# A change to a kernel

A Trainium2 kernel in raw Bass. Each change is traced through the code before it is run; then its result is given, and at the end why.

## The inputs

From the reference program:

~~~python
kernel_name = 'mk_adj_ffn_d1_adj_r2_7d1583'
~~~

The reference program's inputs, by name, type and shape:

~~~text
x: float32 [2048, 256]
adj: int32 [2048, 2048]
nodemask: int32 [2048]
L0_gnn_h_target: float32 [2048, 256]
L0_gnn_ln1_scale: float32 [256]
L0_gnn_ln1_bias: float32 [256]
L0_gnn_Wq: float32 [256, 256]
L0_gnn_bq: float32 [256]
L0_gnn_Wk: float32 [256, 256]
L0_gnn_bk: float32 [256]
L0_gnn_Wv: float32 [256, 256]
L0_gnn_bv: float32 [256]
L0_gnn_Wo: float32 [256, 256]
L0_gnn_bo: float32 [256]
L0_gnn_ln2_scale: float32 [256]
L0_gnn_ln2_bias: float32 [256]
L0_gnn_W1: float32 [256, 1024]
L0_gnn_W2: float32 [1024, 256]
L0_ffn_gate_w: float32 [8, 256]
L0_ffn_w1: float32 [8, 256, 1024]
L0_ffn_b1: float32 [8, 1024]
L0_ffn_w2: float32 [8, 1024, 256]
L0_ffn_b2: float32 [8, 256]
~~~

## The kernel

This version passes the check below. Parts that the changes do not touch are left out, as marked.

~~~python
from contextlib import ExitStack
import concourse.bass as bass
import concourse.mybir as mybir
F32 = mybir.dt.float32
F16 = mybir.dt.float16
BF16 = mybir.dt.bfloat16
I32 = mybir.dt.int32
ALU = mybir.AluOpType
ACT = mybir.ActivationFunctionType
AX_X = mybir.AxisListType.X
P = 128
EPS = 1e-5
BIG = 1e30
AHEAD_QK = 3
RING = 4
UNITS = 16
def evacuated_by(k, g):
    return "act" if g in (0, 2) or (g == 1 and k % 4 == 0) else "dve"
def evac_count(engine, it, k, g):
    four = {"act": 9, "dve": 7}[engine]
    within = sum(evacuated_by(kk, gg) == engine
                 for kk in range(k % 4 + 1) for gg in range(4) if (kk, gg) <= (k % 4, g))
    return it * (four * UNITS // 4) + (k // 4) * four + within
def wait(eng, sem, value):
    if not isinstance(value, int) or value > 0:
        eng.wait_ge(sem, value)
def peeled(eng, n):
    def run(body):
        body(0)
        with eng.Fori(1, n) as i:
            body(i)
    return run
def hold(eng, sem, value, passed):
    wait(eng, sem, value)
    eng.sem_inc(passed, 1)
def build(nc, x, adj, nodemask, h_target, ln1_scale, ln1_bias, Wq, bq, Wk, bk, Wv, bv, Wo, bo,
          ln2_scale, ln2_bias, W1, W2, gate_w, w1, b1, w2, b2, out):
    N, D = x.shape
    H, HD = 8, D // 8
    NT = N // P
    ND = D // P
    F = W1.shape[1]
    NF = F // P
    E, NFE = w1.shape[0], w1.shape[2] // P
    CAP = -(-5 * N // (4 * E))
    SLOTS = E * CAP
    ROWS = [P, P, CAP - 2 * P]
    NG = 4
    GT = NT // NG
    GW = GT * P
    ROUNDS = NT * H // UNITS
    HG = 4
    SCALE = 1.0 / float(HD) ** 0.5
    FAR = float(1 << 20)
    assert GW == 512 and NT == 16 and 4 * HD == P and UNITS == 2 * H
    slots_in = nc.dram_tensor("slots_in", (SLOTS, D), F32, kind="Internal").ap()
    slots_out = nc.dram_tensor("slots_out", (SLOTS, D), F32, kind="Internal").ap()
    with ExitStack() as ctx:
        def sb(name, shape, dt=F32):
            return ctx.enter_context(nc.sbuf_tensor(name, shape, dt))
        def sem(name):
            return ctx.enter_context(nc.semaphore(name))
        ps = ctx.enter_context(nc.psum_tensor("ps", [P, 8, 512], F32))
        xn = sb("xn", [P, NT, D])
# ... lines 65 to 68 left out
        wqkvo = sb("wqkvo", [P, 4, ND, D])
# ... lines 70 to 73 left out
        ident = sb("ident", [P, P])
        fold = sb("fold", [P, HD])
        before = sb("before", [P, P])
# ... lines 77 to 99 left out
        def view(arena, at, words, dt=F32):
            a = arena[:, at:at + words]
            return a if dt == F32 else a.bitcast(dt)
# ... lines 103 to 114 left out
        ctxT = view(keys_q_arena, 6144, 1024).rearrange("p (k n) -> p k n", k=ND)
# ... lines 116 to 125 left out
        chosen_in, chosen_out = (view(work, 1824 + 8 * i, 8).rearrange("p (t k) -> p t k", t=GT) for i in range(2))
        chunk_sel, sel_before = (view(work, 1840 + 8 * i, 8) for i in range(2))
        top, total, inv = (view(work, 1856 + 16 * i, 16) for i in range(3))
        weight = [view(work, 1904 + 16 * i, 16) for i in range(2)]
# ... lines 130 to 138 left out
        eout = [view(keys_q_arena, 9856 + 768 * i, 768).rearrange("p (j d) -> p j d", j=3) for i in range(2)]
        got = [xn, ht]
        x_in = [sem(f"x_in{g}") for g in range(NG)]
        ht_in = [sem(f"ht_in{g}") for g in range(NG)]
        w_in, small_in, rows_in, mask_row_in, mask_row_ready, zero_done = map(
            sem, ("w_in", "small_in", "rows_in", "mask_row_in", "mask_row_ready", "zero_done"))
        consts, gp_step, zeros_set = map(sem, ("consts", "gp_step", "zeros_set"))
        ln_step, sqrt_done = sem("ln_step"), sem("sqrt_done")
        prep_dve, prep_pe = sem("prep_dve"), sem("prep_pe")
        norm_step, residual_step = sem("norm_step"), sem("residual_step")
        turned1, turned1_out, proj_psum, f_out, hi_out, lo_out = map(
            sem, ("turned1", "turned1_out", "proj_psum", "f_out", "hi_out", "lo_out"))
        v_psum, v_out = sem("v_psum"), sem("v_out")
        stacked = [sem(f"stacked{hq}") for hq in range(4)]
        adj_in, mask_ready, mask_used = sem("adj_in"), sem("mask_ready"), sem("mask_used")
        scores, masked = sem("scores"), sem("masked")
        exp_done, turned = sem("exp_done"), sem("turned")
        pool_passed, dve_passed = sem("pool_passed"), sem("dve_passed")
        evac = {"act": sem("evac_act"), "dve": sem("evac_dve")}
        pv_done, part_out, folded = sem("pv_done"), sem("part_out"), sem("folded")
        rinv_done, ctx_ready = sem("rinv_done"), sem("ctx_ready")
        w1_in, w2_in, x2_in = sem("w1_in"), sem("w2_in"), sem("x2_in")
        cxT_psum, cxT_out, wo_psum, attn_step, u_ready = map(
            sem, ("cxT_psum", "cxT_out", "wo_psum", "attn_step", "u_ready"))
        uT_psum, uT_out, h_psum, h_out, y_psum, y_out, xn3_ready = map(
            sem, ("uT_psum", "uT_out", "h_psum", "h_out", "y_psum", "y_out", "xn3_ready"))
        n3T_psum, n3T_out, gate_psum, gate_out = map(sem, ("n3T_psum", "n3T_out", "gate_psum", "gate_out"))
        ln2_step, ln3_step, sqrt2, sqrt3 = map(sem, ("ln2_step", "ln3_step", "sqrt2", "sqrt3"))
        rank_step, sel_ready, pos_psum, pos_out, slot_step = map(
            sem, ("rank_step", "sel_ready", "pos_psum", "pos_out", "slot_step"))
        weight_step, gate_exp = sem("weight_step"), sem("gate_exp")
        routed, scattered = sem("routed"), sem("scattered")
        ew_in, xin_in, b2_in, eo_stored = ([sem(f"{name}{i}") for i in range(2)]
                                           for name in ("ew_in", "xin_in", "b2_in", "eo_stored"))
        xinT_psum, xinT_out, eh_psum, eh_out, eo_psum, eo_out, b1_ready = map(
            sem, ("xinT_psum", "xinT_out", "eh_psum", "eh_out", "eo_psum", "eo_out", "b1_ready"))
        gathered = [sem(f"gathered{g}") for g in range(NG)]
        mixed, mix_step, stored = sem("mixed"), sem("mix_step"), sem("stored")
        def moments(v, n, st, base, ln_step=ln_step):
            m, a, b, ve, r = mean[:, 0:n], tmpa[:, 0:n], tmpb[:, 0:n], vare[:, 0:n], rstd[:, 0:n]
            v.tensor_tensor(m, st[:, :, 1], st[:, :, 4], ALU.add).then_inc(ln_step, 1)
            v.tensor_tensor(a, st[:, :, 1], st[:, :, 4], ALU.subtract).then_inc(ln_step, 1)
            v.tensor_tensor(b, st[:, :, 2], st[:, :, 5], ALU.add).then_inc(ln_step, 1)
            v.wait_ge(ln_step, base + 3)
            v.tensor_scalar(m, m, 0.5, None, ALU.mult).then_inc(ln_step, 1)
            v.scalar_tensor_tensor(out=ve, in0=a, scalar=0.25, in1=a, op0=ALU.mult, op1=ALU.mult).then_inc(ln_step, 1)
            v.wait_ge(ln_step, base + 5)
            v.scalar_tensor_tensor(out=a, in0=b, scalar=1.0 / D, in1=ve, op0=ALU.mult, op1=ALU.add).then_inc(ln_step, 1)
            v.wait_ge(ln_step, base + 6)
            v.tensor_scalar(ve, a, EPS, None, ALU.add).then_inc(ln_step, 1)
# ... lines 189 to 201 left out
        LN_STEPS = 12
        LN_CHUNK = GT + LN_STEPS
        A_STEPS = 10
        RANK_STEPS, SLOT_STEPS = 5, 13
        STACKS = 16 * 4 * 4
        NORM1 = NT + LN_STEPS
        def rounds(eng, body, n=ROUNDS):
            body(0, True, False)
            with eng.Fori(1, n - 1) as it:
                body(it, False, False)
            body(n - 1, False, True)
        block = ctx.enter_context(nc.Block())
        @block.sync
        def _(sp):
            def load_tiles(dst, src, arrived, g):
                sp.dma_start(dst[:, g * GT:(g + 1) * GT, :],
                             src[g * GW:(g + 1) * GW, :].rearrange("(j p) d -> p j d", p=P)).then_inc(arrived[g], 16)
            for g in range(NG):
                load_tiles(ht, h_target, ht_in, g)
# ... lines 221 to 225 left out
            for i, w in enumerate((Wq, Wk, Wv, Wo)):
                sp.dma_start(wqkvo[:, i, :, :], w.rearrange("(k p) n -> p k n", p=P)).then_inc(w_in, 16)
            for g in range(NG):
                load_tiles(xn, x, x_in, g)
            sp.dma_start(mask_row.bitcast(I32), nodemask.partition_broadcast(P)).then_inc(mask_row_in, 16)
            for i, r in enumerate((ln1_scale, ln1_bias, bv, bo, ln2_scale, ln2_bias)):
# ... lines 232 to 239 left out
            def stack(dst, parts, hq, tokens):
                for slot, part in enumerate(parts):
                    sp.dma_start(dst[HD * slot:HD * (slot + 1), hq:H:4, tokens],
                                 split[part][HD * hq:HD * (hq + 1), :, tokens]).then_inc(stacked[hq], 16)
            for n in range(4):
                dst, parts = ((qst, (0, 0, 1, 1)), (kst, (2, 3, 2, 3)))[n // 2]
                tokens = slice((n % 2) * N // 2, (n % 2 + 1) * N // 2)
                sp.wait_ge(lo_out, 2 * ND * (n + 1))
                for hq in range(4):
                    for slot, part in enumerate(parts):
                        sp.dma_start(dst[HD * slot:HD * (slot + 1), hq:H:4, tokens],
                                     split[part][HD * hq:HD * (hq + 1), :, tokens]).then_inc(stacked[hq], 16)
            sp.dma_start(w1_sb[:, :, :], W1.rearrange("(k p) n -> p k n", p=P)).then_inc(w1_in, 16)
            with sp.Fori(2, NT) as t:
                sp.wait_ge(mask_ready, t)
                sp.dma_start(adj_sb[:, :], adj[bass.ds(t * P, P), :]).then_inc(adj_in, 16)
            sp.wait_ge(ctx_ready, NT)
            sp.dma_start(x2[:, :, :], x.rearrange("(t p) d -> p t d", p=P)).then_inc(x2_in, 16)
            sp.dma_start(w2_sb[:, :, :], W2.rearrange("(k p) n -> p k n", p=P)).then_inc(w2_in, 16)
            def load_weights(e, i):
                sp.dma_start(ew1[i], w1[bass.ds(e, 1), :, :].rearrange("e (k p) f -> p (e k) f", p=P)).then_inc(ew_in[i], 16)
                sp.dma_start(ew2[i], w2[bass.ds(e, 1), :, :].rearrange("e (k p) f -> p (e k) f", p=P)).then_inc(ew_in[i], 16)
                sp.dma_start(b2_row[i], b2[bass.ds(e, 1), :].rearrange("e d -> (e d)").partition_broadcast(P)).then_inc(b2_in[i], 16)
            def load_rows(e, i):
                sp.dma_start(xin[i][:, 0:2, :],
                             slots_in[bass.ds(e * CAP, 2 * P), :].rearrange("(j p) d -> p j d", p=P)).then_inc(xin_in[i], 16)
                sp.dma_start(xin[i][0:ROWS[2], 2, :],
                             slots_in[bass.ds(e * CAP + 2 * P, ROWS[2]), :]).then_inc(xin_in[i], 16)
            load_weights(0, 0)
            load_weights(1, 1)
            sp.wait_ge(scattered, 16 * 2 * NT)
            load_rows(0, 0)
            load_rows(1, 1)
            def store_rows(e, i):
                sp.dma_start(slots_out[bass.ds(e * CAP, 2 * P), :].rearrange("(j p) d -> p j d", p=P),
                             eout[i][:, 0:2, :]).then_inc(eo_stored[i], 16)
                sp.dma_start(slots_out[bass.ds(e * CAP + 2 * P, ROWS[2]), :],
                             eout[i][0:ROWS[2], 2, :]).then_inc(eo_stored[i], 16)
            with sp.Fori(1, E // 2) as pair:
                for i in range(2):
                    sp.wait_ge(eo_out, 4 * pair + 2 * i - 2)
                    load_weights(pair * 2 + i, i)
                    load_rows(pair * 2 + i, i)
                    store_rows(pair * 2 + i - 2, i)
            for i in range(2):
                sp.wait_ge(eo_out, 2 * (E - 2 + i + 1))
                store_rows(E - 2 + i, i)
            with sp.Fori(0, NG) as g:
                sp.wait_ge(mixed, GT * g + GT)
                sp.dma_start(out[bass.ds(g * GW, GW), :].rearrange("(j p) d -> p j d", p=P),
                             x2[:, bass.ds(g * GT, GT), :]).then_inc(stored, 16)
            sp.wait_ge(stored, 16 * NG)
        @block.gpsimd
        def _(pool):
            pool.memset(mask_sb[1][:, :], 0.0).then_inc(zeros_set, 1)
            for k in range(2):
                pool.memset(choice[:, k, :], float(k)).then_inc(consts, 1)
            pool.memset(ident[:, :], 0.0).then_inc(gp_step, 1)
            pool.memset(fold[:, :], 0.0).then_inc(gp_step, 1)
            pool.memset(before[:, :], 1.0).then_inc(gp_step, 1)
# ... lines 300 to 303 left out
            pool.wait_ge(gp_step, 4)
            pool.affine_select(out=ident[:, :], in_=ident[:, :], compare_op=ALU.not_equal, fill=1.0,
                               base=0, pattern=[[-1, P]], channel_multiplier=1).then_inc(consts, 1)
            pool.affine_select(out=before[:, :], in_=before[:, :], compare_op=ALU.is_gt, fill=0.0,
# ... lines 308 to 334 left out
            with pool.Fori(1, NT // 2) as pair:
                for m in range(2):
                    pool.wait_ge(adj_in, 32 * pair + 16 * m + 16)
                    hold(pool, mask_used, 2 * pair + m - 1, pool_passed)
                    pool.tensor_scalar(mask_sb[m][:, :], adj_sb[:, :], 0.0, BIG, ALU.is_equal, ALU.mult)\
# ... lines 340 to 357 left out
        def _(act):
            def first_root(i):
                act.wait_ge(ln_step, i * NORM1 + NT + 7)
                act.activation(sdev[:, 0:NT], vare[:, 0:NT], ACT.Sqrt).then_inc(sqrt_done, 1)
            def turned_group(n):
                act.wait_ge(turned1, n + 1)
                for c in range(ND):
                    act.activation(turned_c[n % 2][:, c, :], ps[:, 2 * (n % 2) + c, :], ACT.Identity,
                                   scale=cols[:, 2, c:c + 1], bias=cols[:, 3, c:c + 1]).then_inc(turned1_out, 1)
            def high_parts(n):
                g, of_keys = n % NG, n // NG
                act.wait_ge(f_out, n + 1)
                for c in range(ND):
                    bias = cols[:, 1 if of_keys else 4, c:c + 1]
                    act.activation(split[2 * of_keys][:, c, g * GW:(g + 1) * GW], masked_c[n % 2][:, c, :],
                                   ACT.Identity, bias=bias).then_inc(hi_out, 1)
# ... lines 374 to 389 left out
            def exponentials(it, k, half):
                n, s = it * UNITS + k, k % UNITS
                if half == 0:
                    wait(act, masked, 2 * n + 2)
                    if s % H == 0:
                        wait(act, ctx_ready, it * 2 + k // H - 1)
                part = logits[s % RING][:, half * 1024:(half + 1) * 1024]
                act.activation(part, part, ACT.Exp, bias=least[:, 1, s:s + 1], scale=-1.0,
                               accum_out=rowsum[:, half, s:s + 1]).then_inc(exp_done, 1)
            def copy_out(it, k, g):
                n = it * UNITS + k
                if g == 0:
                    wait(act, pv_done, n - 1)
                wait(act, turned, 4 * n + g + 1)
                act.activation(probsT[k % 2][:, g * 512:(g + 1) * 512], ps[:, 4 + g % 2, :], ACT.Copy)\
                   .then_inc(evac["act"], 1)
            def partial_contexts(it, k):
                G = it * (UNITS // HG) + (k - 5) // HG
                wait(act, pv_done, G * HG + HG)
                wait(act, folded, G)
                act.activation(ctx_part, ps[:, 6, :], ACT.Copy).then_inc(part_out, 1)
            def act_round(it, first, last):
                for k in range(UNITS):
                    if k % HG == 1 and not (first and k < 5):
                        partial_contexts(it, k)
                    for g in range(4):
                        if evacuated_by(k, g) == "act":
                            copy_out(it, k, g)
                        if g % 2 == 1 and not (last and k + 2 >= UNITS):
                            exponentials(it, k + 2, g // 2)
            for k in range(2):
                for half in range(2):
                    exponentials(0, k, half)
            for hq in range(4):
                act.wait_ge(stacked[hq], STACKS)
            rounds(act, act_round)
            partial_contexts(ROUNDS, 1)
            def turned_contexts(c):
                act.wait_ge(cxT_psum, c + 1)
                act.activation(ctxT[:, :, :], ps[:, 0:2, :], ACT.Copy).then_inc(cxT_out, 1)
            def root_of_norm(c, ln_step, root):
                act.wait_ge(ln_step, c * LN_CHUNK + GT + 7)
                act.activation(sdev[:, 0:GT], vare[:, 0:GT], ACT.Sqrt).then_inc(root, 1)
            def turned_norm3(c):
                act.wait_ge(n3T_psum, c + 1)
                act.activation(xn3T[:, :, :], ps[:, 0:2, :], ACT.Copy).then_inc(n3T_out, 1)
            turned_contexts(0)
            root_of_norm(0, ln2_step, sqrt2)
            for c in range(NG):
                act.wait_ge(uT_psum, c + 1)
                act.activation(uT[:, :, :], ps[:, 0:2, :], ACT.Copy).then_inc(uT_out, 1)
                for f in range(NF):
                    act.wait_ge(h_psum, c * NF + f + 1)
                    act.activation(hid[:, f, :], ps[:, 4 + (f + 2) % 4, :], ACT.Gelu_apprx_tanh).then_inc(h_out, 1)
                    if f == 1 and c:
                        root_of_norm(c - 1, ln3_step, sqrt3)
                    if f == 3 and c < NG - 1:
                        turned_contexts(c + 1)
                if c:
                    turned_norm3(c - 1)
                if c < NG - 1:
                    root_of_norm(c + 1, ln2_step, sqrt2)
            root_of_norm(NG - 1, ln3_step, sqrt3)
            turned_norm3(NG - 1)
            act.wait_ge(weight_step, 2)
            act.activation(ex, z, ACT.Exp).then_inc(gate_exp, 1)
            with act.Fori(0, E // 2) as pair:
                for i in range(2):
                    act.wait_ge(xinT_psum, pair * 2 + i + 1)
                    act.activation(xinT[:, :, :], ps[:, 0:2, 0:CAP], ACT.Copy).then_inc(xinT_out, 1)
                    act.wait_ge(b1_ready, pair * 2 + i + 1)
                    for f in range(NFE):
                        act.wait_ge(eh_psum, (pair * 2 + i) * NFE + f + 1)
                        act.activation(ehid[i][:, f, :], ps[:, 2 + f % 4, 0:CAP], ACT.Gelu,
                                       bias=b1_e[i][:, f:f + 1]).then_inc(eh_out, 1)
        @block.vector
        def _(v):
            def row_stats(rows, arrived, count):
                for t in range(NT):
                    if arrived and t % GT == 0:
                        v.wait_ge(arrived[t // GT], 16)
                    v.bn_stats(stats[:, t, :], rows[:, t, :]).then_inc(ln_step, 1)
                v.wait_ge(ln_step, count + NT)
            def norm_rows(rows, g):
                for t in range(g * GT, (g + 1) * GT):
                    v.tensor_scalar(rows[:, t, :], rows[:, t, :], mean[:, t:t + 1], rstd[:, t:t + 1],
                                    ALU.subtract, ALU.mult).then_inc(norm_step, 1)
            def mask_group(n):
                g, bank = n % NG, 4 if n >= NG else 4 + 2 * (n % 2)
                if n == 0:
                    v.wait_ge(mask_row_ready, 1)
                v.wait_ge(proj_psum, n + 1)
                wait(v, lo_out, ND * (n - 1))
                v.tensor_tensor(masked_c[n % 2], ps[:, bank:bank + 2, :],
                                mask_row[:, g * GW:(g + 1) * GW].unsqueeze(1).broadcast_to((P, ND, GW)),
                                ALU.mult).then_inc(f_out, 1)
            def low_parts(n):
                g, of_keys = n % NG, n // NG
                v.wait_ge(f_out, n + 1)
                v.wait_ge(hi_out, ND * n + ND)
                for c in range(ND):
                    bias = cols[:, 1 if of_keys else 4, c:c + 1]
                    v.scalar_tensor_tensor(out=split[2 * of_keys + 1][:, c, g * GW:(g + 1) * GW],
                                           in0=masked_c[n % 2][:, c, :], scalar=bias,
                                           in1=split[2 * of_keys][:, c, g * GW:(g + 1) * GW],
                                           op0=ALU.add, op1=ALU.subtract).then_inc(lo_out, 1)
            def masked_values(g):
                v.wait_ge(v_psum, g + 1)
                for j in range(GT):
                    t = g * GT + j
                    v.scalar_tensor_tensor(out=vals[:, t, :], in0=ps[:, 6 + j // 2, (j % 2) * D:(j % 2 + 1) * D],
                                           scalar=nmask[:, t:t + 1], in1=rows_sb[:, 2, :],
                                           op0=ALU.mult, op1=ALU.add).then_inc(v_out, 1)
# ... lines 503 to 516 left out
            v.wait_ge(w_in, 16 * 4)
            v.tensor_scalar(wqkvo[:, 0, :, :], wqkvo[:, 0, :, :], -SCALE, None, ALU.mult).then_inc(prep_dve, 1)
            row_stats(xn, x_in, NORM1)
            v.wait_ge(norm_step, NT)
# ... lines 521 to 545 left out
            def mask_and_reduce(it, k, half):
                n, s = it * UNITS + k, k % UNITS
                if half == 0:
                    wait(v, turned, 4 * (n - RING) + 4)
                    if s % H == 0:
                        wait(v, mask_ready, it * 2 + k // H + 1)
                else:
                    wait(v, masked, 2 * n + 1)
                hold(v, scores, 2 * n + half + 1, dve_passed)
                view3 = (lambda a: a[:, half * 1024:(half + 1) * 1024].rearrange("p (b n) -> p b n", b=2))
                v.tensor_tensor_reduce(
                    out=view3(logits[s % RING]), in0=ps[:, 2 * half:2 * half + 2, :],
                    in1=view3(mask_sb[s // H]), scale=1.0, scalar=3.0e38 if half == 0 else least[:, 0, s:s + 1],
                    op0=ALU.add, op1=ALU.min, accum_out=least[:, half, s:s + 1]).then_inc(masked, 1)
            def copy_out(it, k, g):
                n = it * UNITS + k
                wait(v, pv_done, n - 1)
                wait(v, turned, 4 * n + g + 1)
                v.tensor_copy(probsT[k % 2][:, g * 512:(g + 1) * 512], ps[:, 4 + g % 2, :]).then_inc(evac["dve"], 1)
            def normalise(it, k):
                t, par = it * 2 + (k - 11) // H, ((k - 11) // H) % 2
                wait(v, folded, 2 * t + 2)
                wait(v, exp_done, 2 * (8 * t + 8))
                v.tensor_tensor(rows2[:, par, :], rowsum[:, 0, par * H:par * H + H],
                                rowsum[:, 1, par * H:par * H + H], ALU.add).then_inc(rinv_done, 1)
                wait(v, rinv_done, 2 * t + 1)
                v.reciprocal(rinv[:, par, :], rows2[:, par, :]).then_inc(rinv_done, 1)
                wait(v, rinv_done, 2 * t + 2)
                dst = xn[:, bass.ds(t, 1), :] if not isinstance(t, int) else xn[:, t:t + 1, :]
                v.tensor_tensor(dst.rearrange("p a (h d) -> p (a h) d", h=H),
                                ps[:, 7, 0:D].rearrange("p (h d) -> p h d", h=H),
                                rinv[:, par, :].unsqueeze(2).broadcast_to((P, H, HD)), ALU.mult).then_inc(ctx_ready, 1)
            def dve_round(it, first, last):
                for k in range(UNITS):
                    ahead = not (last and k + AHEAD_QK >= UNITS)
                    for half in range(2):
                        if evacuated_by(k, 2 * half + 1) == "dve":
                            copy_out(it, k, 2 * half + 1)
                        if ahead:
                            mask_and_reduce(it, k + AHEAD_QK, half)
                    if (k + AHEAD_QK) % H == H - 1 and ahead:
                        wait(v, masked, 2 * (it * UNITS + k + AHEAD_QK) + 2)
                        v.sem_inc(mask_used, 1)
                    if k % H == 3 and not (first and k < 11):
                        normalise(it, k)
            for k in range(AHEAD_QK):
                if k == 2:
                    for hq in range(4):
                        v.wait_ge(stacked[hq], STACKS)
                for half in range(2):
                    mask_and_reduce(0, k, half)
            rounds(v, dve_round)
            normalise(ROUNDS, 3)
            v.memset(sel_before, 0.0).then_inc(slot_step, 1)
            row = lambda i: rows_sb[:, i, :].unsqueeze(1).broadcast_to((P, GT, D))
            tiles = lambda c: slice(c * GT, (c + 1) * GT)
            def attention_residual(c):
                step, base = c * A_STEPS, c * LN_CHUNK
                nm = nmask[:, tiles(c)].unsqueeze(2).broadcast_to((P, GT, D))
                wait(v, attn_step, step)
                v.wait_ge(wo_psum, c + 1)
                v.tensor_tensor(u_c, ps[:, 2:4, :].rearrange("p b (j d) -> p (b j) d", j=2), row(3), ALU.add)\
                    .then_inc(attn_step, 1)
                v.wait_ge(attn_step, step + 1)
                v.tensor_tensor(u_c, u_c, nm, ALU.mult).then_inc(attn_step, 1)
                v.wait_ge(attn_step, step + 2)
                v.tensor_tensor(u_c, u_c, ht[:, tiles(c), :], ALU.add).then_inc(attn_step, 1)
                v.wait_ge(attn_step, step + 3)
                for j in range(GT):
                    v.bn_stats(stats[:, j, :], u_c[:, j, :]).then_inc(ln2_step, 1)
                v.wait_ge(ln2_step, base + GT)
                moments(v, GT, stats[:, 0:GT, :], base + GT, ln2_step)
                inverse_root(v, GT, base + GT, sqrt2, c + 1, ln2_step)
                for j in range(GT):
                    v.tensor_scalar(u_c[:, j, :], u_c[:, j, :], mean[:, j:j + 1], rstd[:, j:j + 1],
                                    ALU.subtract, ALU.mult).then_inc(attn_step, 1)
                v.wait_ge(attn_step, step + 7)
                v.tensor_tensor(u_c, u_c, row(4), ALU.mult).then_inc(attn_step, 1)
                v.wait_ge(attn_step, step + 8)
                v.tensor_tensor(u_c, u_c, row(5), ALU.add).then_inc(attn_step, 1)
                v.wait_ge(attn_step, step + 9)
                v.tensor_tensor(u_c, u_c, nm, ALU.mult).then_inc(u_ready, 1)
                if c == 0:
                    v.wait_ge(x2_in, 16)
                v.wait_ge(u_ready, c + 1)
                v.tensor_tensor(x2[:, tiles(c), :], x2[:, tiles(c), :], u_c, ALU.add).then_inc(attn_step, 1)
            def ffn_residual(c):
                base = c * LN_CHUNK
                v.wait_ge(attn_step, (c + 1) * A_STEPS)
                v.wait_ge(y_psum, c + 1)
                v.tensor_tensor(x2[:, tiles(c), :], ps[:, 4:6, :].rearrange("p b (j d) -> p (b j) d", j=2),
                                x2[:, tiles(c), :], ALU.add).then_inc(y_out, 1)
                v.wait_ge(y_out, c + 1)
                for j in range(GT):
                    v.bn_stats(stats[:, j, :], x2[:, c * GT + j, :]).then_inc(ln3_step, 1)
                v.wait_ge(ln3_step, base + GT)
                moments(v, GT, stats[:, 0:GT, :], base + GT, ln3_step)
                inverse_root(v, GT, base + GT, sqrt3, c + 1, ln3_step)
                for j in range(GT):
                    v.tensor_scalar(vals[:, c * GT + j, :], x2[:, c * GT + j, :], mean[:, j:j + 1],
                                    rstd[:, j:j + 1], ALU.subtract, ALU.mult).then_inc(xn3_ready, 1)
# ... lines 647 to 664 left out
            def choose_slots(c):
# ... lines 666 to 669 left out
                v.wait_ge(pos_psum, c + 1)
                v.tensor_copy(p, ps[:, 3, 0:GT * E].rearrange("p (j e) -> p j e", j=GT)).then_inc(pos_out, 1)
                v.wait_ge(pos_out, c + 1)
                v.tensor_scalar(from_slot, p, float(CAP - 1), None, ALU.min).then_inc(slot_step, 1)
                v.tensor_scalar(over, p, float(CAP), FAR, ALU.is_ge, ALU.mult).then_inc(slot_step, 1)
                v.tensor_tensor(to_slot, p, start, ALU.add).then_inc(slot_step, 1)
                v.tensor_tensor(pick, per_choice(rank[:, tiles(c), :]), choice[:, :, :].unsqueeze(1).broadcast_to((P, GT, 2, E)),
                                ALU.is_equal).then_inc(slot_step, 1)
                v.tensor_reduce(chunk_sel, sel[:, tiles(c), :].rearrange("p t e -> p e t"), AX_X, ALU.add)\
                    .then_inc(slot_step, 1)
                v.wait_ge(slot_step, step + 5)
                v.tensor_tensor(from_slot, from_slot, start, ALU.add).then_inc(slot_step, 1)
                v.tensor_tensor(to_slot, to_slot, over, ALU.add).then_inc(slot_step, 1)
                v.tensor_tensor(sel_before, sel_before, chunk_sel, ALU.add).then_inc(slot_step, 1)
                v.wait_ge(slot_step, step + 8)
                v.tensor_tensor(prod_in, pick, per_choice(from_slot), ALU.mult).then_inc(slot_step, 1)
                v.tensor_tensor(prod_out, pick, per_choice(to_slot), ALU.mult).then_inc(slot_step, 1)
                v.wait_ge(slot_step, step + 10)
                v.tensor_reduce(chosen_in, prod_in, AX_X, ALU.add).then_inc(slot_step, 1)
                v.tensor_reduce(chosen_out, prod_out, AX_X, ALU.add).then_inc(slot_step, 1)
                v.wait_ge(slot_step, step + 12)
                v.tensor_copy(idx_in[:, tiles(c), :], chosen_in).then_inc(slot_step, 1)
                v.tensor_copy(idx_out[:, tiles(c), :], chosen_out).then_inc(routed, 1)
            attention_residual(0)
            for c in range(NG):
                if c:
                    ffn_residual(c - 1)
                if c > 1:
                    choose_slots(c - 2)
                if c < NG - 1:
                    attention_residual(c + 1)
                if c:
                    rank_experts(c - 1)
            ffn_residual(NG - 1)
            choose_slots(NG - 2)
            rank_experts(NG - 1)
            choose_slots(NG - 1)
            count = [0]
            def link(ins):
                count[0] += 1
                ins.then_inc(weight_step, 1)
                v.wait_ge(weight_step, count[0])
# ... lines 712 to 728 left out
            @peeled(v, E // 2)
            def _(pair):
                for i in range(2):
                    e = pair * 2 + i
                    v.tensor_copy(b1_e[i], b1T[:, bass.ds(e * NFE, NFE)]).then_inc(b1_ready, 1)
                    v.wait_ge(b2_in[i], pair * 16 + 16)
                    wait(v, eo_stored[i], pair * 32)
                    v.wait_ge(eo_psum, e + 1)
                    v.tensor_tensor(eout[i][:, 0:2, :], ps[:, 6, :].rearrange("p (j d) -> p j d", j=2),
                                    b2_row[i].unsqueeze(1).broadcast_to((P, 2, D)), ALU.add).then_inc(eo_out, 1)
                    v.tensor_tensor(eout[i][0:ROWS[2], 2, :], ps[0:ROWS[2], 7, 0:D], b2_row[i][0:ROWS[2], :], ALU.add)\
                        .then_inc(eo_out, 1)
            for t in range(NT):
                if t % GT == 0:
# ... lines 743 to 749 left out
        def _(pe):
            pe.wait_ge(consts, 7)
            pe.wait_ge(gp_step, 8)
            pe.wait_ge(prep_dve, 1)
            pe.transpose(ps[:, 4, 0:NT], nm_f[:, :], ident[0:NT, 0:NT]).then_inc(prep_pe, 1)
            for k in range(ND):
                last = pe.transpose(ps[:, 5, k * E:(k + 1) * E], gw_rows[:, k * P:(k + 1) * P], ident[0:E, 0:E])
            last.then_inc(prep_pe, 1)
            pe.transpose(ps[:, 6, 0:E * NFE], b1_rows[:, :], ident[0:E * NFE, 0:E * NFE]).then_inc(prep_pe, 1)
            def turn_rows_of(src, g, bank, done):
                for k in range(ND):
                    for j in range(GT):
                        last = pe.transpose(ps[:, bank + k, j * P:(j + 1) * P], src[:, g * GT + j, k * P:(k + 1) * P], ident[:, :])
                last.then_inc(done, 1)
            def turn_normed(n):
                src, g = (ht, n) if n < NG else (xn, n - NG)
                pe.wait_ge(norm_step, GT * (n + 1) + (NT if n >= NG else 0))
                wait(pe, turned1_out, ND * (n - 1))
                turn_rows_of(src, g, 2 * (n % 2), turned1)
# ... lines 769 to 799 left out
            def score(it, k, half):
                n, s = it * UNITS + k, k % UNITS
                if isinstance(n, int) and n < 4 and half == 0:
                    pe.wait_ge(stacked[n], STACKS)
                wait(pe, masked, 2 * (n - 1) + half + 1)
                at = (it * 2 + k // H) * P
                q = qst[:, s % H, bass.ds(at, P)] if not isinstance(at, int) else qst[:, s % H, at:at + P]
                for c in range(2):
                    last = pe.matmul(ps[:, 2 * half + c, :], q, kst[:, s % H, (2 * half + c) * 512:(2 * half + c + 1) * 512],
                                     start=True, stop=True)
                last.then_inc(scores, 1)
            def turn(it, k, g):
                n = it * UNITS + k
                if g % 2 == 0:
                    wait(pe, exp_done, 2 * n + 1 + g // 2)
                pk, pg = (k, g - 2) if g >= 2 else (k - 1, g + 2)
                if not (isinstance(n, int) and n == 0 and g < 2):
                    by = evacuated_by(pk, pg)
                    wait(pe, evac[by], evac_count(by, it, pk, pg))
                for b in range(4):
                    s = 4 * g + b
                    last = pe.transpose(ps[:, 4 + g % 2, b * P:(b + 1) * P], logits[k % RING][:, s * P:(s + 1) * P], ident[:, :])
                last.then_inc(turned, 1)
            def contexts(it, k, half):
                n, h = it * UNITS + k, k % H
                if half == 0:
                    for by in ("act", "dve"):
                        wait(pe, evac[by], evac_count(by, it, k, 3))
                    if k % HG == 0:
                        wait(pe, part_out, it * (UNITS // HG) + k // HG)
                for s in range(8 * half, 8 * half + 8):
                    j = s % 4
                    last = pe.matmul(ps[j * HD:(j + 1) * HD, 6, (h % HG) * P:(h % HG + 1) * P],
                                     vals[:, s, h * HD:(h + 1) * HD], probsT[k % 2][:, s * P:(s + 1) * P],
                                     start=(s < 4), stop=(s >= 12))
                if half:
                    last.then_inc(pv_done, 1)
            def fold_parts(it, k):
                G, g2 = it * (UNITS // HG) + (k - 6) // HG, ((k - 6) // HG) % 2
                wait(pe, part_out, G + 1)
                if g2 == 0:
                    wait(pe, ctx_ready, it * 2 + (k - 6) // H)
                for h in range(HG):
                    at = (g2 * HG + h) * HD
                    last = pe.matmul(ps[:, 7, at:at + HD], ctx_part[:, h * P:(h + 1) * P], fold[:, :],
                                     start=True, stop=True)
                last.then_inc(folded, 1)
            def pe_round(it, first, last):
                for k in range(UNITS):
                    for half in range(2):
                        turn(it, k, 2 * half)
                        turn(it, k, 2 * half + 1)
                        if not (first and k == 0):
                            contexts(it, k - 1, half)
                        if not (last and k + AHEAD_QK >= UNITS):
                            score(it, k + AHEAD_QK, half)
                    if k % HG == 2 and not (first and k < 6):
                        fold_parts(it, k)
            pe.wait_ge(v_out, NT)
            for k in range(AHEAD_QK):
                for half in range(2):
                    score(0, k, half)
            rounds(pe, pe_round)
            contexts(ROUNDS, -1, 0)
            contexts(ROUNDS, -1, 1)
            fold_parts(ROUNDS, 2)
            def turn_chunk(src, done):
                for k in range(ND):
                    for j in range(GT):
                        last = pe.transpose(ps[:, k, j * P:(j + 1) * P], src[:, j, k * P:(k + 1) * P], ident[:, :])
                last.then_inc(done, 1)
            def turn_contexts(c):
                turn_chunk(xn[:, c * GT:(c + 1) * GT, :], cxT_psum)
            def project_contexts(c):
                pe.wait_ge(cxT_out, c + 1)
                wait(pe, pos_out, c - 2)
                for j in range(GT):
                    for k in range(ND):
                        last = pe.matmul(ps[:, 2 + j // 2, (j % 2) * D:(j % 2 + 1) * D], ctxT[:, k, j * P:(j + 1) * P],
                                         wqkvo[:, 3, k, :], start=(k == 0), stop=(k == ND - 1))
                last.then_inc(wo_psum, 1)
            def turn_norm3(c):
                pe.wait_ge(xn3_ready, c * GT + GT)
                turn_chunk(vals[:, c * GT:(c + 1) * GT, :], n3T_psum)
            def gate_logits(c):
                pe.wait_ge(n3T_out, c + 1)
                pe.wait_ge(attn_step, min(c + 2, NG - 1) * A_STEPS + 1)
                for j in range(GT):
                    for k in range(ND):
                        last = pe.matmul(ps[:, 2, j * E:(j + 1) * E], xn3T[:, k, j * P:(j + 1) * P], gwT[:, k, :],
                                         start=(k == 0), stop=(k == ND - 1))
                last.then_inc(gate_psum, 1)
            def queue_positions(c):
                pe.wait_ge(sel_ready, c + 1)
                s = sel[:, c * GT:(c + 1) * GT, :]
                pe.matmul(ps[:, 3, 0:GT * E], before[:, :], s, start=True, stop=False)
                for t in range(1, GT):
                    pe.matmul(ps[:, 3, t * E:GT * E].rearrange("p (t e) -> p t e", e=E), ones[:, :],
                              s[:, t - 1:t, :].broadcast_to((P, GT - t, E)), start=False, stop=False)
                pe.matmul(ps[:, 3, 0:GT * E].rearrange("p (t e) -> p t e", e=E), ones[:, :],
                          sel_before.unsqueeze(1).broadcast_to((P, GT, E)), start=False, stop=True).then_inc(pos_psum, 1)
            pe.wait_ge(ctx_ready, NT)
            turn_contexts(0)
            project_contexts(0)
            pe.wait_ge(w1_in, 16)
            for c in range(NG):
                pe.wait_ge(u_ready, c + 1)
                turn_chunk(u_c, uT_psum)
                pe.wait_ge(uT_out, c + 1)
                for f in range(NF):
                    if f == 2:
                        wait(pe, y_out, c)
                    if f > 3:
                        pe.wait_ge(h_out, c * NF + f - 3)
                    for k in range(ND):
                        last = pe.matmul(ps[:, 4 + (f + 2) % 4, :], w1_sb[:, k, f * P:(f + 1) * P], uT[:, k, :],
                                         start=(k == 0), stop=(k == ND - 1))
                    last.then_inc(h_psum, 1)
                    if f == 3 and c < NG - 1:
                        turn_contexts(c + 1)
                    if f == 3 and c > 1:
                        queue_positions(c - 2)
                if c < NG - 1:
                    project_contexts(c + 1)
                if c:
                    turn_norm3(c - 1)
                if c == 0:
                    pe.wait_ge(w2_in, 16)
                pe.wait_ge(h_out, c * NF + NF)
                for j in range(GT):
                    for f in range(NF):
                        last = pe.matmul(ps[:, 4 + j // 2, (j % 2) * D:(j % 2 + 1) * D], hid[:, f, j * P:(j + 1) * P],
                                         w2_sb[:, f, :], start=(f == 0), stop=(f == NF - 1))
                    if j == 1 and c:
                        gate_logits(c - 1)
                last.then_inc(y_psum, 1)
# ... lines 936 to 939 left out
            def turn_rows(e, i):
                pe.wait_ge(xin_in[i], 32 * (e // 2) + 32 if isinstance(e, int) else 16 * (e - i) + 32)
                for k in range(ND):
                    for j, r in enumerate(ROWS):
                        last = pe.transpose(ps[:, k, j * P:j * P + r], xin[i][0:r, j, k * P:(k + 1) * P], ident[0:r, 0:r])
                last.then_inc(xinT_psum, 1)
            def expert_pair(pair, first, final):
                for i in range(2):
                    e = pair * 2 + i
                    pe.wait_ge(ew_in[i], pair * 32 + 32)
                    pe.wait_ge(xinT_out, e + 1)
                    for f in range(NFE):
# ... lines 952 to 958 left out
                    pe.wait_ge(eh_out, e * NFE + NFE)
                    wait(pe, eo_out, 2 * e)
                    for j, r in enumerate(ROWS):
                        dst = ps[:, 6, j * D:(j + 1) * D] if j < 2 else ps[0:r, 7, 0:D]
# ... lines 963 to 968 left out
_INS = ["x", "adj", "nodemask", "L0_gnn_h_target", "L0_gnn_ln1_scale", "L0_gnn_ln1_bias", "L0_gnn_Wq", "L0_gnn_bq",
# ... lines 970 to 972 left out
def kernel(**inputs):
# ... lines 974 to 978 left out
    for name in _INS:
        a = np.ascontiguousarray(inputs[name])
        arrays[f"in_{name}"] = a
        args.append(nc.dram_tensor(f"in_{name}", a.shape, mybir.dt.from_np(a.dtype), kind="ExternalInput").ap())
    out = nc.dram_tensor("out", inputs["x"].shape, F32, kind="ExternalOutput").ap()
# ... lines 984 to 987 left out
~~~

## The check

Each version is built for the chip and then run in the instruction-level simulator with its race detector on. The run must end, and the outputs must be finite and agree with the reference within bounds. A version can fail by a data race, a semaphore race, a deadlock, NaN or inf, wrong values, a read of memory that it has not written, or a refusal by the build. The simulator fills memory that was never written with NaN and refuses most reads of bytes that still belong to an earlier tile. The race detector takes semaphore waits and drains, with what follows from them, as order. Queue order serves between TensorE's matmuls and transposes, except in the row-tile case below; on another engine it does not order a compute instruction's write after an earlier compute instruction's read, whatever the distance. It also counts as data races, when nothing orders them, two engines on one PSUM bank and 32-partition quadrant, reads included; two matmuls from different row tiles of one tiling mode into one bank and quadrant; and two Pool instructions in which different Q7 cores both read or both write the same 16 partitions, the cores being counted from each operand's start partition. A wait on an engine's compute instruction covers its earlier compute instructions. Most reads of SBUF or PSUM bytes last written under another tensor's name are refused, padding included.

## Change 1, to the kernel above

~~~diff
--- before.py
+++ after.py
@@ -153,7 +153,7 @@
         adj_in, mask_ready, mask_used = sem("adj_in"), sem("mask_ready"), sem("mask_used")
         scores, masked = sem("scores"), sem("masked")
         exp_done, turned = sem("exp_done"), sem("turned")
-        pool_passed, dve_passed = sem("pool_passed"), sem("dve_passed")
+        pool_passed, dve_passed, sp_passed = sem("pool_passed"), sem("dve_passed"), sem("sp_passed")
         evac = {"act": sem("evac_act"), "dve": sem("evac_dve")}
         pv_done, part_out, folded = sem("pv_done"), sem("part_out"), sem("folded")
         rinv_done, ctx_ready = sem("rinv_done"), sem("ctx_ready")
@@ -253,7 +253,7 @@
             with sp.Fori(2, NT) as t:
                 sp.wait_ge(mask_ready, t)
                 sp.dma_start(adj_sb[:, :], adj[bass.ds(t * P, P), :]).then_inc(adj_in, 16)
-            sp.wait_ge(ctx_ready, NT)
+            sp.wait_ge(masked, 2 * NT * H)
             sp.dma_start(x2[:, :, :], x.rearrange("(t p) d -> p t d", p=P)).then_inc(x2_in, 16)
             sp.dma_start(w2_sb[:, :, :], W2.rearrange("(k p) n -> p k n", p=P)).then_inc(w2_in, 16)
             def load_weights(e, i):
@@ -265,6 +265,7 @@
                              slots_in[bass.ds(e * CAP, 2 * P), :].rearrange("(j p) d -> p j d", p=P)).then_inc(xin_in[i], 16)
                 sp.dma_start(xin[i][0:ROWS[2], 2, :],
                              slots_in[bass.ds(e * CAP + 2 * P, ROWS[2]), :]).then_inc(xin_in[i], 16)
+            sp.wait_ge(ctx_ready, NT)
             load_weights(0, 0)
             load_weights(1, 1)
             sp.wait_ge(scattered, 16 * 2 * NT)
@@ -277,9 +278,9 @@
                              eout[i][0:ROWS[2], 2, :]).then_inc(eo_stored[i], 16)
             with sp.Fori(1, E // 2) as pair:
                 for i in range(2):
-                    sp.wait_ge(eo_out, 4 * pair + 2 * i - 2)
+                    hold(sp, eo_out, 4 * pair + 2 * i - 2, sp_passed)
+                    load_rows(pair * 2 + i, i)
                     load_weights(pair * 2 + i, i)
-                    load_rows(pair * 2 + i, i)
                     store_rows(pair * 2 + i - 2, i)
             for i in range(2):
                 sp.wait_ge(eo_out, 2 * (E - 2 + i + 1))
@@ -408,8 +409,13 @@
                 wait(act, pv_done, G * HG + HG)
                 wait(act, folded, G)
                 act.activation(ctx_part, ps[:, 6, :], ACT.Copy).then_inc(part_out, 1)
+            def turned_contexts(c):
+                act.wait_ge(cxT_psum, c + 1)
+                act.activation(ctxT[:, :, :], ps[:, 0:2, :], ACT.Copy).then_inc(cxT_out, 1)
             def act_round(it, first, last):
                 for k in range(UNITS):
+                    if last and k == UNITS - 2:
+                        turned_contexts(0)
                     if k % HG == 1 and not (first and k < 5):
                         partial_contexts(it, k)
                     for g in range(4):
@@ -424,16 +430,13 @@
                 act.wait_ge(stacked[hq], STACKS)
             rounds(act, act_round)
             partial_contexts(ROUNDS, 1)
-            def turned_contexts(c):
-                act.wait_ge(cxT_psum, c + 1)
-                act.activation(ctxT[:, :, :], ps[:, 0:2, :], ACT.Copy).then_inc(cxT_out, 1)
             def root_of_norm(c, ln_step, root):
                 act.wait_ge(ln_step, c * LN_CHUNK + GT + 7)
                 act.activation(sdev[:, 0:GT], vare[:, 0:GT], ACT.Sqrt).then_inc(root, 1)
             def turned_norm3(c):
                 act.wait_ge(n3T_psum, c + 1)
                 act.activation(xn3T[:, :, :], ps[:, 0:2, :], ACT.Copy).then_inc(n3T_out, 1)
-            turned_contexts(0)
+            turned_contexts(1)
             root_of_norm(0, ln2_step, sqrt2)
             for c in range(NG):
                 act.wait_ge(uT_psum, c + 1)
@@ -443,7 +446,7 @@
                     act.activation(hid[:, f, :], ps[:, 4 + (f + 2) % 4, :], ACT.Gelu_apprx_tanh).then_inc(h_out, 1)
                     if f == 1 and c:
                         root_of_norm(c - 1, ln3_step, sqrt3)
-                    if f == 3 and c < NG - 1:
+                    if f == 3 and 0 < c < NG - 1:
                         turned_contexts(c + 1)
                 if c:
                     turned_norm3(c - 1)
@@ -595,14 +598,13 @@
                 for half in range(2):
                     mask_and_reduce(0, k, half)
             rounds(v, dve_round)
-            normalise(ROUNDS, 3)
-            v.memset(sel_before, 0.0).then_inc(slot_step, 1)
             row = lambda i: rows_sb[:, i, :].unsqueeze(1).broadcast_to((P, GT, D))
             tiles = lambda c: slice(c * GT, (c + 1) * GT)
             def attention_residual(c):
                 step, base = c * A_STEPS, c * LN_CHUNK
                 nm = nmask[:, tiles(c)].unsqueeze(2).broadcast_to((P, GT, D))
                 wait(v, attn_step, step)
+                wait(v, uT_psum, c)
                 v.wait_ge(wo_psum, c + 1)
                 v.tensor_tensor(u_c, ps[:, 2:4, :].rearrange("p b (j d) -> p (b j) d", j=2), row(3), ALU.add)\
                     .then_inc(attn_step, 1)
@@ -691,6 +693,8 @@
                 v.tensor_copy(idx_in[:, tiles(c), :], chosen_in).then_inc(slot_step, 1)
                 v.tensor_copy(idx_out[:, tiles(c), :], chosen_out).then_inc(routed, 1)
             attention_residual(0)
+            normalise(ROUNDS, 3)
+            v.memset(sel_before, 0.0).then_inc(slot_step, 1)
             for c in range(NG):
                 if c:
                     ffn_residual(c - 1)
@@ -844,6 +848,22 @@
                     last = pe.matmul(ps[:, 7, at:at + HD], ctx_part[:, h * P:(h + 1) * P], fold[:, :],
                                      start=True, stop=True)
                 last.then_inc(folded, 1)
+            def turn_chunk(src, done):
+                for k in range(ND):
+                    for j in range(GT):
+                        last = pe.transpose(ps[:, k, j * P:(j + 1) * P], src[:, j, k * P:(k + 1) * P], ident[:, :])
+                last.then_inc(done, 1)
+            def turn_contexts(c):
+                pe.wait_ge(ctx_ready, GT * c + GT)
+                turn_chunk(xn[:, c * GT:(c + 1) * GT, :], cxT_psum)
+            def project_contexts(c):
+                pe.wait_ge(cxT_out, c + 1)
+                wait(pe, pos_out, c - 2)
+                for j in range(GT):
+                    for k in range(ND):
+                        last = pe.matmul(ps[:, 2 + j // 2, (j % 2) * D:(j % 2 + 1) * D], ctxT[:, k, j * P:(j + 1) * P],
+                                         wqkvo[:, 3, k, :], start=(k == 0), stop=(k == ND - 1))
+                last.then_inc(wo_psum, 1)
             def pe_round(it, first, last):
                 for k in range(UNITS):
                     for half in range(2):
@@ -855,6 +875,11 @@
                             score(it, k + AHEAD_QK, half)
                     if k % HG == 2 and not (first and k < 6):
                         fold_parts(it, k)
+                    if last and k == UNITS - 3:
+                        pe.wait_ge(masked, 2 * NT * H)
+                        turn_contexts(0)
+                    if last and k == UNITS - 2:
+                        project_contexts(0)
             pe.wait_ge(v_out, NT)
             for k in range(AHEAD_QK):
                 for half in range(2):
@@ -863,21 +888,6 @@
             contexts(ROUNDS, -1, 0)
             contexts(ROUNDS, -1, 1)
             fold_parts(ROUNDS, 2)
-            def turn_chunk(src, done):
-                for k in range(ND):
-                    for j in range(GT):
-                        last = pe.transpose(ps[:, k, j * P:(j + 1) * P], src[:, j, k * P:(k + 1) * P], ident[:, :])
-                last.then_inc(done, 1)
-            def turn_contexts(c):
-                turn_chunk(xn[:, c * GT:(c + 1) * GT, :], cxT_psum)
-            def project_contexts(c):
-                pe.wait_ge(cxT_out, c + 1)
-                wait(pe, pos_out, c - 2)
-                for j in range(GT):
-                    for k in range(ND):
-                        last = pe.matmul(ps[:, 2 + j // 2, (j % 2) * D:(j % 2 + 1) * D], ctxT[:, k, j * P:(j + 1) * P],
-                                         wqkvo[:, 3, k, :], start=(k == 0), stop=(k == ND - 1))
-                last.then_inc(wo_psum, 1)
             def turn_norm3(c):
                 pe.wait_ge(xn3_ready, c * GT + GT)
                 turn_chunk(vals[:, c * GT:(c + 1) * GT, :], n3T_psum)
@@ -898,9 +908,9 @@
                               s[:, t - 1:t, :].broadcast_to((P, GT - t, E)), start=False, stop=False)
                 pe.matmul(ps[:, 3, 0:GT * E].rearrange("p (t e) -> p t e", e=E), ones[:, :],
                           sel_before.unsqueeze(1).broadcast_to((P, GT, E)), start=False, stop=True).then_inc(pos_psum, 1)
-            pe.wait_ge(ctx_ready, NT)
-            turn_contexts(0)
-            project_contexts(0)
+            turn_contexts(1)
+            pe.wait_ge(attn_step, 1)
+            project_contexts(1)
             pe.wait_ge(w1_in, 16)
             for c in range(NG):
                 pe.wait_ge(u_ready, c + 1)
@@ -915,11 +925,11 @@
                         last = pe.matmul(ps[:, 4 + (f + 2) % 4, :], w1_sb[:, k, f * P:(f + 1) * P], uT[:, k, :],
                                          start=(k == 0), stop=(k == ND - 1))
                     last.then_inc(h_psum, 1)
-                    if f == 3 and c < NG - 1:
+                    if f == 3 and 0 < c < NG - 1:
                         turn_contexts(c + 1)
                     if f == 3 and c > 1:
                         queue_positions(c - 2)
-                if c < NG - 1:
+                if 0 < c < NG - 1:
                     project_contexts(c + 1)
                 if c:
                     turn_norm3(c - 1)
~~~

### Trace

1. Hunks in order.
   - `sp_passed` is a new semaphore.
   - SP's gate before the `x2` and `w2_sb` loads becomes `masked >= 2*NT*H` = 256. `ctx_ready >= 16` now stands before `load_weights(0, 0)`.
   - In the expert loop, the wait becomes `hold`, and `load_rows` precedes `load_weights`.
   - ACT runs `turned_contexts(0)` inside the last round at k = 14 and `turned_contexts(1)` after the rounds. Later calls need 0 < c < NG-1.
   - DVE gains `wait(v, uT_psum, c)`, and `normalise(ROUNDS, 3)` and the `sel_before` memset move behind `attention_residual(0)`.
   - PE runs `turn_contexts(0)` (banks 0-1) after k = 13 and `project_contexts(0)` (banks 2-3) after k = 14. `turn_contexts(1)` and `project_contexts(1)` follow the rounds. The wait `ctx_ready >= 16` goes, replaced by `GT * c + GT` in each `turn_contexts(c)`.

2. Does SP's earlier gate free the right bytes? `masked` reaches 256 when unit 127 has been reduced, which follows every score matmul and so every read of `qst` and `kst`. The offsets of `x2` and `w2_sb` are left out. If they lie on keys and queries, the gate suffices; nothing printed contradicts that.

3. Expert loop. At pair = 1, i = 0 the wait is `eo_out >= 2`, so expert 0 is finished. Its transposes from `xin[0]` precede `eo_psum`, so `load_rows(2, 0)` may overwrite. At the last pair, p = E/2-1, i = 1 waits for 4p, which is experts 0 to 2p-1, again e-2 included. Weight and row semaphores are separate, so the swap mixes no counts. `sp_passed` has no waiter. This part closes.

4. Can the last round deadlock? PE ends k = 13 with `masked >= 256`. DVE reduces unit 15 of the round during its own k = 12, needing score 15 (PE at k = 12) and `turned` of unit 11. Its `normalise` at k = 11 needs `folded >= 30`, given by the PE fold at k = 10. So 256 is reached. `turn_contexts(0)` needs `ctx_ready >= 4`, long past. ACT meets `turned_contexts(0)` at the start of k = 14, after its k = 13 work, which PE's k = 13 feeds. PE's `fold_parts` at k = 14 has g2 = 0 and needs `ctx_ready >= 15`, met by DVE's k = 11 `normalise` of t = 14. Then `project_contexts(0)` waits `cxT_out >= 1`, which ACT gives. No cycle.

5. Banks 0-3 in that stretch: transposes into 0-1 and matmuls into 2-3 come after `masked >= 256`, so DVE has read all scores. ACT's `ctxT` write over the key arena follows `cxT_psum`, whose PE instruction comes after all score matmuls. Closed.

6. Can DVE finish `attention_residual(0)` before `normalise(ROUNDS, 3)`? It needs `wo_psum >= 1` (given at k = 14), `x2_in` (SP waits only for `masked`) and `sqrt2 >= 1`. ACT reaches `root_of_norm(0)` after `partial_contexts(ROUNDS, 1)` and `turned_contexts(1)`. The former has G = 31 and needs `pv_done >= 128` and `folded >= 31`. The latter needs `cxT_psum >= 2`, which PE gives after `fold_parts(ROUNDS, 2)`, with G = 31, g2 = 1, hence no `ctx_ready` wait. `turn_contexts(1)` needs only 8. No cycle here either.

7. `u_c` at c = 1: `project_contexts(1)` now precedes `turn_chunk(u_c, uT_psum)` of c = 0, so `wo_psum >= 2` no longer shows that PE has read `u_c`. The new `wait(v, uT_psum, c)` closes that. Banks 2-3 are guarded by `pe.wait_ge(attn_step, 1)` before `project_contexts(1)`. For `project_contexts(2)`, `u_ready >= 2` comes first. Banks 0-1 alternate through `cxT_out` and `uT_out`. Closed.

8. The removed `pe.wait_ge(ctx_ready, NT)` also showed that the last `normalise` had read bank 7. What stands there now? `normalise(ROUNDS, 3)` has t = 15, par = 1, and reads `ps[:, 7, 0:D]`, last written by `fold_parts(ROUNDS, 2)`, in columns 128-255. It is now issued after all of `attention_residual(0)`.

   PE in c = 0: `pe.wait_ge(u_ready, 1)`, turn into banks 0-1, `uT_out >= 1`, then `ps[:, 4 + (f + 2) % 4, :]`. For f = 0 that is bank 6, for f = 1 bank 7. `if f > 3` gives no wait at f = 1; f = 2 has `wait(pe, y_out, 0)`, which is nothing.

9. Does any wait reach `ctx_ready >= 16` before f = 1? `u_ready` reaches 1 at the last multiply of `attention_residual(0)`, on DVE ahead of the `x2` add and of the whole `normalise`. `uT_out` comes from ACT, which waited only on `uT_psum` and earlier events. `w1_in` was issued before the adjacency loop. `turn_contexts(1)` asks for 8; the first request for 16 is `turn_contexts(3)` in c = 2. SP's wait for 16 leads only to expert weights. Thus nothing orders PE's f = 1 matmul into bank 7, all quadrants, after DVE's read of columns 0-255.

10. Timing cannot mend it: DVE still has the `x2` add, the row-sum add and the reciprocal to do, and PE has eight transposes, an ACT copy and two matmuls. Whichever wins, the pair is unordered. The PSUM page of the Trainium skill says a TensorE write and a VectorE read on one bank and quadrant collide and must be guarded by a semaphore. If PE wins, tile 15's context is overwritten too.

11. Remaining places: the `sel_before` memset still precedes `choose_slots(0)` on DVE; parts of `choose_slots` are left out. Bank 6 at f = 0 is safe, since `fold_parts(ROUNDS, 2)` waited `part_out >= 32`, after ACT's last read of it.

12. Forecast: no deadlock arises on the traced path, and the new handshakes for `u_c`, `ctxT` and banks 0-3 hold. The unordered pair on bank 7, the f = 1 hidden-layer matmul of chunk 0 against the delayed `normalise(ROUNDS, 3)`, exists on every schedule. Wrong values would be only a possible consequence, so a data race should be reported first.

Verdict before the run: it fails with a data race (chance of passing: 4 in 100).

### Result

The version failed with a data race.

~~~text
PsumBankConflict: PSUM bank conflict (core 0): PE WRITE(ps) and the earlier DVE READ(ps) both use PSUM bank 7, partitions 0-31, and nothing orders them: the earlier instruction is DVE instruction #989 and engine PE is only synchronized with DVE instructions through #985.
Prior Instruction I-2837 : DVE TensorTensor wait:S[rinv_done]>=32 out=[dt.float32@xn_set+3840:[[4096, 128], [1, 256]]] in=[dt.float32@ps_set+3584:[[4096, 128], [1, 256]], dt.float32@rinv_set+8:[[16, 128], [1, 8], [0, 32]]] op=AluOpType.mult  update:S[ctx_ready]++1
Current Instruction I-6292 :  PE Matmult out=[dt.float32@ps_set+3584:[[4096, 128], [1, 512]]] in=[dt.float32@keys_q_arena_set+12288:[[16384, 128], [1, 512]], dt.float32@w1_sb_set+128:[[2048, 128], [1, 128]]] start_tensor_calc=True stop_tensor_calc=False tile_size=(128, 128) tile_position=(0, 0) 
~~~

## Trying a fix

Steps 8 and 9 found this fault: PE I-6292 is the f = 1 matmul into bank 7, and DVE I-2837, #989, is `normalise(ROUNDS, 3)`, while PE knows DVE only through #985. A repair can make PE wait for `ctx_ready` = NT before that matmul.

~~~diff
--- before.py
+++ after.py
@@ -918,4 +918,6 @@
                 pe.wait_ge(uT_out, c + 1)
                 for f in range(NF):
+                    if c == 0 and f == 1:
+                        pe.wait_ge(ctx_ready, NT)
                     if f == 2:
                         wait(pe, y_out, c)
~~~

The sixteenth `ctx_ready` comes from the bank 7 read itself, so every later write there follows it. No cycle arises: DVE reaches that `normalise` after `attention_residual(0)`, which needs only `wo_psum` = 1, `x2_in` and `sqrt2` = 1, and `folded` = 32 is already given. The remaining risk is a second fault after this point, in chunks 1 to 3 or the reordered expert loads, partly in left-out lines; their printed counts hold. Chance of passing: 88 in 100.

The patched version passed the check.

The pass confirms that PE's wait closes the bank 7 pair and that no second fault shows in the simulator; the patched version was not run on a chip. It cures the fault and keeps every part of the change, but PE's f = 1 group can no longer overlap DVE's late `normalise`. Issuing `normalise(ROUNDS, 3)` ahead of `attention_residual(0)` would also order the pair through `u_ready >= 1`, at the cost of that part of the change, so the wait for `ctx_ready` = NT was not the only possible repair.

## Why change 1 failed

The deciding rule is the check's, and the Trainium skill's PSUM page gives it too: two engines on one bank and quadrant need a semaphore between them.

Before the change, `pe.wait_ge(ctx_ready, NT)` ahead of the first turned chunk protected bank 7, since the 16th increment sits on the reading multiply. PE's wait for `u_ready >= 1` covered that read as well, because `normalise(ROUNDS, 3)` then stood ahead of `attention_residual(0)` on DVE; the change took away both. By that page, accesses that overlap on a chip raise PSUM_COLLISION and can return wrong data.

The trace in hindsight. Steps 8 and 9 decided it and hold: they named the bank, the chunk, the f and the tile, and found that `u_ready` precedes the `x2` add.

Recounted and holding: `folded >= 30` for DVE's k = 11, G = 31 after the rounds, `cxT_psum >= 2`, 4p for the last expert pair, and eight transposes plus the two f = 0 matmuls ahead of the first f = 1 matmul.

Step 2 rested on left-out arena offsets for `x2` and `w2_sb`, and step 6 on the left-out `inverse_root`. The patched version adds only the one wait and passes. That settles those doubts and bears out steps 3, 4, 5, 7 and 11, for that version in the simulator only.

To carry over. When a consumer's block is issued later and a wait on its completion semaphore is weakened or dropped, list every PSUM bank and quadrant the block reads or writes and find, for the next access to each by another engine, a wait that reaches the block's last access there and not merely an earlier instruction on the block's engine.
